# A change to a kernel

A Trainium2 kernel in raw Bass. Each change is traced through the code before it is run; then its result is given, and at the end why.

## The inputs

From the reference program:

~~~python
kernel_name = 'mk_conv_seq_d2_conv_nchw512_r2_c64233'
~~~

The reference program's inputs, by name, type and shape:

~~~text
x: float32 [8, 256, 48, 48]
L0_conv_Wk: float32 [256, 256]
L0_conv_bk: float32 [256]
L0_conv_Wq: float32 [256, 256]
L0_conv_bq: float32 [256]
L0_conv_Wv: float32 [256, 256]
L0_conv_bv: float32 [256]
L0_conv_Wp: float32 [256, 256]
L0_conv_bp: float32 [256]
L1_conv_w_qkv: float32 [768, 256]
L1_conv_w_dw: float32 [768, 1, 5, 5]
L1_conv_w_pw: float32 [96, 8, 8]
L1_conv_w_proj: float32 [256, 512]
L1_conv_bn_gamma: float32 [256]
L1_conv_bn_beta: float32 [256]
~~~

## The kernel

This version passes the check below. Parts that the changes do not touch are left out, as marked.

~~~python
from contextlib import ExitStack
import concourse.bass as bass
from concourse import mybir
from concourse.alu_op_type import AluOpType as ALU
ACT = mybir.ActivationFunctionType
F32 = mybir.dt.float32
F32R = mybir.dt.float32r
AX = mybir.AxisListType
P = 128
NIMG, C, H, W = 8, 256, 48, 48
HW = H * W
CT = C // P
CHUNK = 8 * W
NCH = HW // CHUNK
HEADS0, HD0 = 8, 32
PAIR = 2 * P
NPAIR = HW // PAIR
DIM, SCALE5 = 8, 5
NU = 6
# ... lines 20 to 22 left out
NG = 8
PY, PX = H // 2, W // 4
PLANE = PY * PX
ROW = PX + 1
PADDED = (PY + 1) * ROW
COLUMNS = (2, 3, 0, 1)
NB = 16
# ... lines 30 to 34 left out
XPART = HW // 4
DT, AG = -(-NG * PADDED // P), HW // (2 * P)
DG = -(-DT // 2)
QPAD = DT * P
REST = 2 * QPAD + 3 * HALF + 2 * HW + HB * PLANE + 2 * (P + 1) - 4 * CT * HW
PRODUCTS = ((0, 0, 0), (0, 1, 0), (2, 0, 1), (2, 1, 1))
SEG = (0, None, DG, 2 * DG)
NTR = 2 * DG
SPIN = HW // 2
SPINS = [[lane // 16 * 16 + 2 * k + lane % 2 for lane in range(32)] for k in range(DIM)]
def slot_of(product):
    _, source, half = PRODUCTS[product]
    return 2 * source + half
def wait_count(eng, sem, value):
    if isinstance(value, int) and value <= 0:
        return
    eng.wait_ge(sem, value)
def settle(eng, value):
    return value if isinstance(value, int) else eng.snap(value)
def image_of(array, i):
    return array[i] if isinstance(i, int) else array[bass.ds(i, 1)].rearrange("o p c t -> p (o c) t")
def cut(array, *shapes):
    pieces, first = [], 0
    for shape in shapes:
        size = 1
        for n in shape:
            size *= n
        names = "abc"[:len(shape)]
        pieces.append(array[:, first:first + size].rearrange(
# ... lines 64 to 70 stand in the diff
        def ps(name, shape):
            return ctx.enter_context(nc.psum_tensor(name, shape, F32))
        xs = sb("xs", [P, 2, CT, HW])
        xhi = sb("xhi", [P, 2, CT, HW], F32R)
        xlo = sb("xlo", [P, 2, CT, HW], F32R)
        wkqv = sb("wkqv", [P, CT, 3 * C])
        whi = sb("whi", [P, CT, 3 * C], F32R)
        wlo = sb("wlo", [P, CT, 3 * C], F32R)
        wp = sb("wp", [P, CT, C])
        bqv = sb("bqv", [P, 2, C])
        bkp = sb("bkp", [P, 2, CT])
        ident = sb("ident0", [P, P])
        mask32 = sb("mask32", [P, P])
        keys = sb("keys", [P, CT, HW])
        nmax = sb("nmax", [P, CT])
        ksum = sb("ksum", [P, CT])
        rk = sb("rk", [P, CT])
        vT = sb("vT", [P, HW // P, C])
        ekT = sb("ekT", [P, 2, 2, C])
        ctxm = sb("ctxm", [P, CT, P])
        qs = sb("qs", [P, NPAIR, 2, HEADS0, HD0])
        qmx = sb("qmx", [P, 2, 2 * HEADS0])
        qsm = sb("qsm", [P, 2, 2 * HEADS0])
        qrc = sb("qrc", [P, 2, 2 * HEADS0])
        mthi = sb("mthi", [P, CT, C], F32R)
        mtlo = sb("mtlo", [P, CT, C], F32R)
        qnhi = sb("qnhi", [P, 2, CT, PAIR], F32R)
        qnlo = sb("qnlo", [P, 2, CT, PAIR], F32R)
        kx = ps("kx", [P, 2, 512])
        qv = ps("qv", [P, 4, 512])
        ep = ps("ep", [P, 2, 512])
        def ebank(n):
# ... lines 103 to 116 stand in the diff
        PIECES = 4
        PIECE = HW // PIECES
        x_first = [sem(f"l0_x_first{s}") for s in range(PIECES)]
        def piece(array, par, s):
            return array[:, par, :, s * PIECE:(s + 1) * PIECE]
        def split_input(eng, par, it):
            eng.wait_ge(x_in[1 - par], (it + 1) * 16)
            return 1 - par
        block = ctx.enter_context(nc.Block())
        @block.sync
        def _(sp):
            sp.dma_start(wkqv[:], dram["wkqv"]).then_inc(wkqv_in, 16)
            for s in range(PIECES):
                sp.dma_start(piece(xs, 0, s), dram["x"][0][:, :, s * PIECE:(s + 1) * PIECE]).then_inc(x_first[s], 16)
# ... lines 131 to 136 stand in the diff
                    stored = settle(sp, (it + 1) * 16)
                    here = settle(sp, 2 * it + par)
                    there = settle(sp, 2 * it + par + 2)
                    sp.wait_ge(x1_done, written)
                    sp.dma_start(image_of(dram["x1"], here),
# ... lines 142 to 153 stand in the diff
            pe.wait_ge(w_lo, 1)
            def product3(out, left, right, start, stop):
                (lhi, llo), (rhi, rlo) = left, right
                nc.tensor.matmul(out, lhi, rhi, start=start, stop=False, skip_group_check=True)
                nc.tensor.matmul(out, lhi, rlo, start=False, stop=False, skip_group_check=True)
                return nc.tensor.matmul(out, llo, rhi, start=False, stop=stop, skip_group_check=True)
            def image(n, par):
                def x_part(kc, first, size):
                    return tuple(x[:, par, kc, first:first + size] for x in (xhi, xlo))
                def w_part(kc, first, size):
                    return tuple(w[:, kc, first:first + size] for w in (whi, wlo))
                def key_group(g):
                    m, c = g // NCH, g % NCH
                    if n == 0 and m == 0:
                        pieces = -(-(c + 1) * CHUNK // PIECE)
                        pe.wait_ge(hi_ready, pieces)
                        pe.wait_ge(lo_ready, pieces)
                    if g < 2:
                        wait_count(pe, x1_done, n * NPAIR - 1 + g)
                    else:
                        pe.wait_ge(k_freed, n * NK + g - 1)
                    for kc in range(CT):
                        mm = product3(kx[:, (g + 1) % 2, :CHUNK], w_part(kc, m * P, P), x_part(kc, c * CHUNK, CHUNK),
                                      kc == 0, kc == CT - 1)
                    mm.then_inc(k_filled, 1)
                def token_major(g):
# ... lines 180 to 183 left out
                    for t in range(2):
                        for kc in range(CT):
                            mm = product3(qv[:, 2 * (g % 2) + t, :], x_part(kc, (2 * g + t) * P, P),
                                          w_part(kc, C, 2 * C), kc == 0, kc == CT - 1)
                    mm.then_inc(qv_filled, 1)
                def turn_keys(g):
                    if g == 0:
                        pe.wait_ge(exp_done, (n + 1) * CT)
# ... lines 192 to 199 left out
                def context(g):
                    pe.wait_ge(e_freed, n * NE + g + 1)
                    pe.wait_ge(v_done, n * NPAIR + g + 1)
                    if g == 0:
                        pe.wait_ge(k_freed, (n + 1) * NK)
# ... lines 205 to 238 left out
                if n:
                    pe.wait_ge(hi_ready, (n + 1) * PIECES)
                    pe.wait_ge(lo_ready, (n + 1) * PIECES)
                for g in range(NK):
                    key_group(g)
                if n == 0:
                    pe.wait_ge(w_in, 16 * NW)
# ... lines 246 to 267 left out
            for it in range(1, NIMG // 2):
# ... lines 269 to 271 left out
        def _(act):
            act.wait_ge(wkqv_in, 16)
            nc.scalar.copy(whi[:], wkqv[:]).then_inc(w_hi, 1)
            def high(par, s):
                nc.scalar.copy(piece(xhi, par, s), piece(xs, par, s)).then_inc(hi_ready, 1)
# ... lines 277 to 279 left out
            act.wait_ge(w_in, 16 * NW)
            def image(n, par, it, nxt):
                def exponentials(g):
                    act.wait_ge(e_filled, n * NE + g + 1)
                    wait_count(act, ctx_step, n * NPAIR + g - 1)
                    nc.scalar.copy(ekT[:, g % 2], ebank(g)).then_inc(e_freed, 1)
# ... lines 286 to 289 left out
                for g in range(NK):
                    m, c = g // NCH, g % NCH
                    act.wait_ge(k_filled, n * NK + g + 1)
                    nc.scalar.activation(keys[:, m, c * CHUNK:(c + 1) * CHUNK], kx[:, (g + 1) % 2, :CHUNK],
                                         ACT.Identity, bias=bkp[:, 0, m:m + 1]).then_inc(k_freed, 1)
                wait_count(act, rk_ready, n)
                for m in range(CT):
                    act.wait_ge(nmax_ready, n * CT + m + 1)
                    nc.scalar.activation(keys[:, m, :], keys[:, m, :], ACT.Exp, bias=nmax[:, m:m + 1],
                                         accum_out=ksum[:, m:m + 1]).then_inc(exp_done, 1)
                for g in range(NPAIR):
# ... lines 301 to 303 left out
                    if nxt and 3 <= g < 3 + PIECES:
                        if g == 3:
                            wait_count(act, qv_filled, n * NPAIR)
# ... lines 307 to 309 left out
                def queries(g):
                    act.wait_ge(e_filled, n * NE + NPAIR + g + 1)
                    wait_count(act, x_filled, n * NPAIR + (g - 1 if g >= 2 else 0))
                    nc.scalar.copy(qnhi[:, g % 2], ebank(NPAIR + g)).then_inc(e_freed, 1)
# ... lines 314 to 326 left out
            for it in range(1, NIMG // 2 - 1):
                for par in range(2):
                    image(2 * it + par, par, it, True)
            for par in range(2):
                image(NIMG - 2 + par, par, NIMG // 2 - 1, par == 0)
        @block.gpsimd
        def _(pool):
            def low(n, par, s):
                pool.wait_ge(hi_ready, n * PIECES + s + 1)
                nc.gpsimd.tensor_tensor(piece(xlo, par, s), piece(xs, par, s), piece(xhi, par, s).bitcast(F32),
                                        ALU.subtract).then_inc(lo_ready, 1)
# ... lines 338 to 348 left out
            for it in range(1, NIMG // 2 - 1):
                for par in range(2):
                    image(2 * it + par, par, True)
            for par in range(2):
                image(NIMG - 2 + par, par, par == 0)
        @block.vector
        def _(dve):
            dve.wait_ge(w_hi, 1)
            nc.vector.tensor_tensor(wlo[:], wkqv[:], whi[:].bitcast(F32), ALU.subtract).then_inc(w_lo, 1)
            for s in range(PIECES):
                dve.wait_ge(hi_ready, s + 1)
                nc.vector.tensor_tensor(piece(xlo, 0, s), piece(xs, 0, s), piece(xhi, 0, s).bitcast(F32),
                                        ALU.subtract).then_inc(lo_ready, 1)
            dve.wait_ge(w_in, 16 * NW)
            def image(n, par):
                def values(g):
                    dve.wait_ge(qv_filled, n * NPAIR + g + 1)
# ... lines 366 to 369 left out
                def shift_q(g):
# ... lines 371 to 379 left out
                    nc.vector.tensor_tensor(qh, qh, qmx[:, g % 2].rearrange("p (h o) -> p h o", o=1).to_broadcast(
                        [P, 2 * HEADS0, HD0]), ALU.subtract).then_inc(q_shifted, 1)
# ... lines 382 to 388 left out
                def low_q(g):
                    dve.wait_ge(e_freed, n * NE + NPAIR + g + 1)
                    wait_count(dve, x_filled, n * NPAIR + (g - 1 if g >= 2 else 0))
                    nc.vector.tensor_tensor(qnlo[:, g % 2], ebank(NPAIR + g), qnhi[:, g % 2].bitcast(F32),
                                            ALU.subtract).then_inc(qnlo_ready, 1)
# ... lines 394 to 401 left out
                wait_count(dve, exp_done, n * CT)
                for m in range(CT):
                    dve.wait_ge(k_freed, n * NK + (m + 1) * NCH)
                    nc.vector.tensor_reduce(nmax[:, m:m + 1], keys[:, m, :], AX.X, ALU.max,
                                            negate=True).then_inc(nmax_ready, 1)
# ... lines 407 to 412 left out
                dve.wait_ge(exp_done, (n + 1) * CT)
# ... lines 414 to 416 left out
                dve.wait_ge(ctx_step, (n + 1) * NPAIR)
                nc.vector.tensor_tensor(ctxm[:], kx[:, 0, 0:CT * P].rearrange("p (h k) -> p h k", h=CT),
                                        mask32[:].rearrange("p (o k) -> p o k", o=1).to_broadcast([P, CT, P]),
                                        ALU.mult).then_inc(ctx_masked, 1)
                low_q(0)
                low_q(1)
                dve.wait_ge(rk_ready, n + 1)
                for h in range(CT):
                    dve.wait_ge(mthi_ready, n * CT + h + 1)
                    nc.vector.scalar_tensor_tensor(out=mtlo[:, h], in0=mbank(h), scalar=rk[:, h:h + 1],
                                                   in1=mthi[:, h].bitcast(F32), op0=ALU.mult, op1=ALU.subtract
                                                   ).then_inc(mtlo_ready, 1)
                for g in range(NPAIR):
                    if 1 <= g < NPAIR - 1:
                        low_q(g + 1)
                    add_x(g)
            for par in range(2):
                image(par, par)
# ... lines 435 to 441 stand in the diff
        def ps(name, shape):
            return ctx.enter_context(nc.psum_tensor(name, shape, F32))
        whi = sb("w1hi", [P, CT, NU, P], F32R)
        wlo = sb("w1lo", [P, CT, NU, P], F32R)
        wproj = sb("wproj", [P, 4, C])
        taps = sb("taps", [P, 2, NB, DIM + KROWS * NG])
        wc = sb("wc", [P, NB, KROWS, DIM, NG])
        ident = sb("ident1", [P, P])
        mask8 = sb("mask8", [P, 2, P])
        headsel = sb("headsel", [P, 2, 2, 32])
# ... lines 452 to 458 stand in the diff
        dsel = sb("dsel", [P, 4, 2, 32])
        mt = sb("mt1", [P, 4, C])
        rhi = sb("rhi", [P, 2, CHUNK], F32R)
        rlo = sb("rlo", [P, 2, CHUNK], F32R)
        spun = sb("spun", [P, 2, SPIN])
        sums = sb("sums", [P, 2, DIM])
        vkd = sb("vkd", [P, 2, DIM + 1])
        pj = ps("pj", [P, 2, 512])
        cv = ps("cv", [P, 2, 512])
# ... lines 468 to 486 stand in the diff
        NDEN = NCH // 2
        NLAY = 16
        Y_CHUNKS = {1: (0, 1), 2: (2, 3), 3: (4, 5)}
        SPREADS = {(0, 5): range(0, 2), (0, 6): range(2, 5), (0, 7): range(5, 8),
                   **{(1, j): range(8 + 2 * j, 10 + 2 * j) for j in range(NG)}}
        spread_raw = stage.rearrange("p h j n -> p (h j n)")[:, 0:8 * P].rearrange("p (c j h) -> p c j h", c=2, j=4)
        def inner(b, plane):
            first = plane * PADDED + ROW
            return qpad[:, b, first:first + WINDOW].rearrange("p (r c) -> p r c", c=ROW)[
                :, :, (0 if plane % 4 >= 2 else 1):(PX if plane % 4 >= 2 else PX + 1)]
        def ring(n, h):
            return (2 * n + h) % 3
        def ring_at(n, h):
            return ((2 * n + h) // 3 + 1) * 16
        def x_part(array, s):
            return array[:, :, s * XPART:(s + 1) * XPART]
        def laid_at(i, u):
            return (NU // 2 * i + u // 2 + 1) * NLAY
        def tiles_of(p, g):
            return range(min(2, DT - 2 * g) if PRODUCTS[p][1] == 0 else 2)
        def raw_slot(p):
            return 1 if p == 2 else 0
        def groups_of(p):
            return DG if PRODUCTS[p][1] == 0 else AG
        def bc_bank(i, k):
            return (cv if i is last_image and k % 4 >= 2 else tr)[:, k % 2]
        def y_bank(k):
            return (cv if k % 4 < 2 else tr)[:, k % 2]
        def shares(groups, first, last):
            return [range(groups * max(0, min(c, last) - first) // (last - first),
                          groups * max(0, min(c + 1, last) - first) // (last - first)) for c in range(NG)]
        def unit_at(i, u):
            return (i, u) if u < NU else (i + 1, u - NU)
# ... lines 520 to 529 stand in the diff
            def replicate(i, u):
                n = i * NU + u
                sp.wait_ge(pj_freed, (n + 1) * NG)
                if n >= 2:
                    for h in range(2):
                        sp.wait_ge(rep_in[ring(n - 2, h)], ring_at(n - 2, h))
                sp.dma_start(dram["padded"][u % 2].rearrange("l p n -> p l n"),
                             qpad[:, u % 2, 0:NG * PADDED].rearrange("p (l n) -> p l n", l=NG)
                             ).then_inc(padded_out[u % 2], 16)
                replica(i, u, 0)
            def replica(i, u, h):
                n = i * NU + u
                size = HB * PADDED + ROW - 1 if h == 0 else HB * PADDED - 1
                sp.wait_ge(padded_out[u % 2], (n // 2 + 1) * 16)
                if 2 * n + h >= 3:
                    sp.wait_ge(cv_filled, (n - 1) * NG + (4 if h else 0))
                rows = dram["padded"][u % 2]
                sp.dma_start(rep[:, ring(n, h), 0:size], bass.AP(
                    rows.tensor, rows.offset + h * HB * PADDED, [[NB * PADDED, P // 2], [1, 2], [1, size]])).then_inc(rep_in[ring(n, h)], 16)
            def lay_store(i, u, halves=range(2)):
                for h in halves:
                    sp.wait_ge(cv_freed, i * (NU * NG) + u * NG + 4 * (h + 1))
                    wait_count(sp, lay_done[u % 2][h], laid_at(i, u - 2))
                    sp.dma_start(dram["phases"][u % 2, 4 * h:4 * h + 4].rearrange("j p n -> p j n"), stage[:, h]
                                 ).then_inc(lay_stored[u % 2][h], 16)
            def lay_load(i, u):
                part, half = PARTS[u], HALVES[u]
                dst = kva[:, part - 1] if part else q[:, 2 + half]
# ... lines 558 to 563 stand in the diff
                    sp.wait_ge(lay_stored[u % 2][h], laid_at(i, u))
                    sp.dma_start(dst[h:P:2], dram["phases"][u % 2, 4 * h:4 * h + 4].rearrange(
                        "j (k o) n -> (j k) (o n)", o=NG)).then_inc(lay_done[u % 2][h], 16)
            def image(i, nxt):
                for u in range(NU):
                    if u + 2 < NU or nxt:
                        ahead, v = unit_at(i, u + 2)
                        sp.wait_ge(wc_ready, 2 * (i * NU + u) + 2)
                        sp.dma_start(taps[:, v % 2], dram["taps"][v]).then_inc(taps_in[v % 2], 16)
                    lay_store(i, u, [0])
                    if u + 1 < NU or nxt:
                        replica(*unit_at(i, u + 1), 1)
                    lay_store(i, u, [1])
                    if u == 3:
                        lay_load(i, 2)
                    if u != 2:
                        lay_load(i, u)
                    if u == 3:
                        sp.wait_ge(pj_filled, i * (NU * NG) + NU * NG)
                        sp.dma_start(x1[:], dram["x1"][i + 1 if nxt else i]).then_inc(x_in if nxt else x_again, 16)
# ... lines 584 to 588 left out
            def store_y(at, chunks):
                span = slice(chunks[0] * CHUNK, (chunks[-1] + 1) * CHUNK)
                sp.dma_start(image_of(dram["y"], at)[:, :, span], q[:, 2:4, span]).then_inc(y_out, 16)
            replicate(0, 0)
            replica(0, 0, 1)
            replicate(0, 1)
            for i in range(NIMG):
                image(i, i + 1 < NIMG)
            sp.wait_ge(y_out, 16 * len(Y_CHUNKS) * (NIMG - 1))
            sp.wait_ge(cv_filled, NIMG * NU * NG)
            for u in (NU - 2, NU - 1):
                for h in range(2):
                    sp.wait_ge(lay_done[u % 2][h], laid_at(NIMG - 1, u))
            sp.wait_ge(tr_filled, NIMG * NTR + AG)
            sp.wait_ge(vkd_ready, 2 * NIMG - 1)
            sp.wait_ge(dsel_ready, 4 * NIMG)
            sp.wait_ge(q_copied, 2 * NIMG)
            for n, (y, x, loaded) in enumerate(early):
                sp.dma_start(y, dram["y"][n]).then_inc(loaded, 16)
                if x is not None:
# ... lines 609 to 616 stand in the diff
                        pe.wait_ge(xlo_ready, 4 * i + c // 2 + 1)
                    g = i * (NU * NG) + u * NG + c
                    wait_count(pe, pj_freed, g - 1)
                    for kc in range(CT):
                        high, low = (a[:, kc, c * PLANE:(c + 1) * PLANE] for a in (xhi[:], xlo[:]))
                        nc.tensor.matmul(pj[:, c % 2, :PLANE], whi[:, kc, u, :], high, start=(kc == 0), stop=False)
                        nc.tensor.matmul(pj[:, c % 2, :PLANE], whi[:, kc, u, :], low, start=False, stop=False)
                        mm = nc.tensor.matmul(pj[:, c % 2, :PLANE], wlo[:, kc, u, :], high, start=False, stop=(kc == CT - 1))
                    mm.then_inc(pj_filled, 1)
            def convolve(i, u, j):
                if j == 0:
                    pe.wait_ge(rep_in[ring(i * NU + u, 0)], ring_at(i * NU + u, 0))
                if j == 4:
                    pe.wait_ge(rep_in[ring(i * NU + u, 1)], ring_at(i * NU + u, 1))
                if j % 4 == 0:
                    pe.wait_ge(wc_ready, 2 * (i * NU + u) + j // 4 + 1)
                wait_count(pe, cv_freed, i * (NU * NG) + u * NG + j - 1)
                if 2 <= u <= 4 and j == 0:
                    wait_count(pe, y_freed, 2 * NCH * i - (10, 6, 2)[u - 2])
                for dy in range(KROWS):
                    for b in range(2):
                        first = (2 * (j % 4) + b) * PADDED + dy * ROW
                        window = rep[:, ring(i * NU + u, j // 4), first:first + WINDOW].rearrange("p (r c) -> p r c", c=ROW)[:, :, 0:PX]
# ... lines 640 to 643 left out
            def product(i, p, groups):
                u, source, _ = PRODUCTS[p]
                base = i * NTR + SEG[p]
                last = groups_of(p) - 1
                def step(g):
                    pe.wait_ge(tr_freed, base + g + 1)
                    if g == 0:
                        wait_count(pe, vk_freed, 2 * i + (p + 1) // 2)
                        pe.wait_ge(ones_set, 1)
# ... lines 653 to 656 left out
                for g in groups:
                    if g == 0 and source == 0:
                        pe.wait_ge(pj_freed, i * (NU * NG) + (u + 2) * NG)
# ... lines 660 to 666 left out
                    for t in tiles_of(p, g):
                        for kv in range(2):
                            first = (2 * g + t) * P
                            src = (kva if source else qpad)[:, kv, first:first + P]
# ... lines 671 to 720 left out
            def output(i, chunks, u):
# ... lines 722 to 725 left out
                for c in chunks:
                    for m in range(CT):
                        k = 2 * c + m
                        if c >= chunks[0] + 2:
# ... lines 730 to 772 left out
                        turn_product(i, 0)
                    if u == 3:
                        project_product(i, 0)
            project(0, 0)
            project(0, 1)
            pe.wait_ge(w_in, 16 * NW)
            pe.wait_ge(spread_ready, 1)
            image(0, False, True)
            for i in range(1, NIMG - 1):
                image(i, True, True)
            image(NIMG - 1, True, False)
            turn_product(last_image, 3)
            project_product(last_image, 3)
            denominators(last_image, 0)
            denominators(last_image, 1)
            spread_out(last_image, range(8))
            denominators(last_image, 2)
            spread_out(last_image, range(8, 4 * NCH))
            output(last_image, range(NCH), None)
# ... lines 792 to 803 stand in the diff
                    act.wait_ge(padded_out[u % 2], (NU // 2 * i + u // 2) * 16)
                    if u in (0, 1):
                        act.wait_ge(tr_filled, i * NTR)
                    if u in (2, 3):
                        act.wait_ge(tr_filled, i * NTR + DG)
                    if u in (4, 5):
                        act.wait_ge(tr_filled, (i + 1) * NTR)
                    if u == 0 or u == 1:
                        wait_count(act, q_copied, 2 * (i - 1) + u + 1)
                for c in chunks:
                    act.wait_ge(pj_filled, i * (NU * NG) + u * NG + c + 1)
                    nc.scalar.copy(inner(u % 2, c), pj[:, c % 2, :PLANE].rearrange("p (r c) -> p r c", c=PX)
                                   ).then_inc(pj_freed, 1)
# ... lines 817 to 822 stand in the diff
                    op = nc.scalar.activation(
                        q[:, HALVES[u], l * PLANE:(l + 2) * PLANE].rearrange("p (l r c) -> p l r c", l=2, r=PY),
                        pair.rearrange("p l (r c) -> p l r c", c=ROW)[:, :, :, 0:PX], ACT.Relu)
                op.then_inc(q_copied, 1)
            def convolve(i, u, j):
                if j % 4 == 0:
                    wait_count(act, lay_stored[(u - 1) % 2][j // 4], laid_at(i, u - 1))
                act.wait_ge(cv_filled, i * (NU * NG) + u * NG + j + 1)
                nc.scalar.activation(stage[:, j // 4, j % 4], cv[:, j % 2, :PLANE], ACT.Copy if PARTS[u] == 2 else ACT.Relu
                                     ).then_inc(cv_freed, 1)
            def product(i, p, groups):
                base = i * NTR + SEG[p]
                for g in groups:
                    act.wait_ge(tr_filled, base + g + 1)
                    wait_count(act, vk_step, base + (g - 1 if g >= 2 else 0))
                    bank = tr[:, g % 2, :].rearrange("p (x t c) -> p x t c", x=2, t=2)
                    n = len(tiles_of(p, g))
                    if PRODUCTS[p][1] == 0:
                        nc.scalar.activation(kvT[:, g % 2, 0, 0:n, 0:P], bank[:, 0, 0:n], ACT.Relu)
                        nc.scalar.copy(kvT[:, g % 2, 1, 0:n, 0:P], bank[:, 1, 0:n]).then_inc(tr_freed, 1)
                    else:
                        nc.scalar.copy(kvT[:, g % 2, :, :, 0:P], bank).then_inc(tr_freed, 1)
                    if g == groups_of(p) - 1:
                        act.wait_ge(vk_step, base + groups_of(p))
                        wait_count(act, dsel_ready, 4 * i + 1 if p == 3 else 4 * (i - 1) + p + 1)
                        nc.scalar.copy(vkraw[:, raw_slot(p), :], vk[:, 0:P + 1]).then_inc(vk_freed, 1)
            def round_reciprocals(i, d):
                act.wait_ge(r_ready, i * NDEN + d + 1)
                wait_count(act, bc_filled, 4 * NCH * i + (8 if d == 2 else 0))
                nc.scalar.copy(rhi[:, d % 2, :], rcp[:, (d % 2) * CHUNK:(d % 2 + 1) * CHUNK]).then_inc(rhi_ready, 1)
            def turn_product(i, p):
                act.wait_ge(sa_filled, 4 * i + p + 1)
                nc.scalar.copy(vkmT[:, p % 2, :], ao[:, 0:P]).then_inc(sa_freed, 1)
            def project_product(i, p):
# ... lines 857 to 859 left out
                nc.scalar.copy(mt[:, slot_of(p), :], ao[:, P:P + C]).then_inc(sb_freed, 1)
            def output(i, chunks):
                for c in chunks:
                    for m in range(CT):
                        act.wait_ge(y_filled, 2 * NCH * i + 2 * c + 2)
                        nc.scalar.copy(q[:, 2 + m, c * CHUNK:(c + 1) * CHUNK], y_bank(2 * c + m)[:, :CHUNK]
# ... lines 866 to 910 left out
            act.wait_ge(w_in, 16 * NW)
            nc.scalar.copy(spread[:], spread_raw).then_inc(spread_ready, 1)
            image(0, False, True)
            for i in range(1, NIMG - 1):
                image(i, True, True)
            image(NIMG - 1, True, False)
# ... lines 917 to 922 left out
        def _(pool):
            nc.gpsimd.memset(rep[:, :, HB * PADDED:], 0.0)
            nc.gpsimd.memset(qpad[:], 0.0).then_inc(zeroed, 1)
            nc.gpsimd.memset(kvT[:, :, 1, :, P:P + 1], 1.0).then_inc(ones_set, 1)
            pool.wait_ge(w_in, 16 * NW)
# ... lines 928 to 944 left out
            def weights(i, u, halves=range(2)):
                for h in halves:
# ... lines 947 to 956 left out
                    op.then_inc(wc_ready, 1)
            def attend(i, ds):
                for d in ds:
                    pool.wait_ge(rhi_ready, i * NDEN + d + 1)
                    wait_count(pool, bc_filled, 4 * NCH * i + (8 if d == 2 else 0))
                    nc.gpsimd.tensor_tensor(rlo[:, d % 2, :], rcp[:, (d % 2) * CHUNK:(d % 2 + 1) * CHUNK],
                                            rhi[:, d % 2, :].bitcast(F32), ALU.subtract).then_inc(rlo_ready, 1)
            weights(0, 0)
            for i in range(NIMG):
                if i:
                    masked(i - 1, 3)
                weights(i, 1, [0])
                if i:
                    attend(i - 1, [0])
                weights(i, 1, [1])
                if i:
                    attend(i - 1, [1, 2])
                weights(i, 2)
                masked(i, 0)
                weights(i, 3)
                masked(i, 1)
                weights(i, 4)
                masked(i, 2)
                weights(i, 5)
                if i != last_image:
                    weights(i + 1, 0)
            masked(last_image, 3)
            attend(last_image, range(NDEN))
# ... lines 985 to 997 stand in the diff
                if share[0] == 0:
                    for u in (PRODUCTS[p][0], PRODUCTS[p][0] + 1):
                        for h in range(2):
                            dve.wait_ge(lay_done[u % 2][h], laid_at(i, u))
                def turn(t):
                    piece = slice(t // DIM * SPIN, (t // DIM + 1) * SPIN)
                    wait_count(dve, spun_summed, first + t - 1)
                    nc.vector.stream_shuffle(spun[:, t % 2], vc[:, piece], SPINS[t % DIM]).then_inc(spun_ready, 1)
                def add(t):
                    piece = slice(t // DIM * SPIN, (t // DIM + 1) * SPIN)
                    out = (sums[:, 0] if t < DIM else sums[:, 1])[:, t % DIM:t % DIM + 1]
                    dve.wait_ge(spun_ready, first + t + 1)
                    nc.vector.scalar_tensor_tensor(out=spun[:, t % 2], in0=kc[:, piece], scalar=1.0, in1=spun[:, t % 2],
                                                   op0=ALU.mult, op1=ALU.mult, accum_out=out).then_inc(spun_summed, 1)
                for t in share:
                    if t == 0:
                        turn(0)
                    if t + 1 < 16:
                        turn(t + 1)
                    add(t)
                if share[-1] == 15:
                    wait_count(dve, dsel_ready, 4 * (i - 1) + p + 1)
                    nc.vector.tensor_reduce(vkd[:, p // 2, DIM:DIM + 1], kc, AX.X, ALU.add)
                    dve.wait_ge(spun_summed, first + 16)
# ... lines 1022 to 1035 left out
            def statistics(i, chunks):
                for c in chunks:
# ... lines 1038 to 1040 left out
            def bnst_at(i, m, c):
                if isinstance(i, int):
                    return bnst[:, m, i, c, :]
                return bnst[:, m, bass.ds(i, 1), c, :].rearrange("p o s -> p (o s)")
# ... lines 1045 to 1065 left out
            for i in range(1, NIMG):
# ... lines 1067 to 1073 left out
def phase_out(nc, dram, sem, bnst, q, x1, early, x_again):
    with ExitStack() as ctx:
        def sb(name, shape):
            return ctx.enter_context(nc.sbuf_tensor(name, shape, F32))
        xb = sb("xb", [P, 2, CT, HW])
# ... lines 1079 to 1086 left out
        g_in, stat, root, load0, load4, scaled, summed, store0, store1, store2, store3, store4 = (
            sem(f"out_{n}") for n in
            "g_in stat root load0 load4 scaled summed store0 store1 store2 store3 store4".split())
        y_third, _, load3 = early[2]
        buffers = ((q[:, 2:4, :], x1[:], load0), *early[:2], (y_third, xb[:, 0], load3), (q[:, 0:2, :], xb[:, 1], load4))
        store = (store0, store1, store2, store3, store4)
        NB = len(buffers)
        order = (NIMG - 1, *range(NIMG - 1))
        block = ctx.enter_context(nc.Block())
        @block.sync
        def _(sp):
            sp.dma_start(gb[:], dram["gb"]).then_inc(g_in, 16)
            for k in range(len(early), NIMG):
# ... lines 1100 to 1102 left out
                if k > len(early):
                    sp.dma_start(y, dram["y"][order[k]]).then_inc(loaded, 16)
                sp.dma_start(x, dram["x1"][order[k]]).then_inc(loaded, 16)
        @block.scalar
        def _(act):
            def store_out(k):
                act.wait_ge(summed, k + 1)
                act.dma_start(dram["out"][order[k]], buffers[k % NB][0]).then_inc(store[k % NB], 16)
# ... lines 1111 to 1113 left out
            for k in range(NIMG):
                y, _, loaded = buffers[k % NB]
# ... lines 1116 to 1122 left out
            store_out(NIMG - 1)
            for r in range(NB):
                act.wait_ge(store[r], 16 * len(range(r, NIMG, NB)))
        @block.vector
        def _(dve):
# ... lines 1128 to 1132 left out
            for m in range(CT):
                step(nc.vector.bn_aggr(agg[:, m], bnst[:, m].rearrange("p i c s -> p (i c s)")))
            step(nc.vector.tensor_scalar(ve[:], agg[:, :, 1], EPS_BN, None, ALU.add))
            dve.wait_ge(root, 1)
            dve.wait_ge(g_in, 16)
            step(nc.vector.reciprocal(r0[:], rt[:]))
            step(nc.vector.tensor_tensor(t0[:], r0[:], r0[:], ALU.mult))
            step(nc.vector.tensor_tensor(t0[:], t0[:], ve[:], ALU.mult))
            step(nc.vector.tensor_scalar(t0[:], t0[:], -0.5, 1.5, ALU.mult, ALU.add))
            step(nc.vector.tensor_tensor(r0[:], r0[:], t0[:], ALU.mult))
            step(nc.vector.tensor_tensor(sc[:], r0[:], gb[:, 0], ALU.mult))
            step(nc.vector.tensor_tensor(t0[:], agg[:, :, 0], sc[:], ALU.mult))
            nc.vector.tensor_tensor(sh[:], gb[:, 1], t0[:], ALU.subtract).then_inc(stat, 1)
            for k in range(NIMG):
                y, x, _ = buffers[k % NB]
                dve.wait_ge(scaled, k + 1)
                if k == 0:
                    dve.wait_ge(x_again, 16)
                nc.vector.tensor_tensor(y, y, x, ALU.add).then_inc(summed, 1)
def build(nc, dram):
    with ExitStack() as ctx:
# ... lines 1154 to 1160 stand in the diff
        y_third = nc.alloc_sbuf_tensor_at("y_third", [P, CT, HW], F32, offset=nc.sbuf_base)
        xhi = ctx.enter_context(nc.sbuf_tensor("x1hi", [P, CT, HW], F32R))
        work = ctx.enter_context(nc.sbuf_tensor("work", [P, 4 * CT * HW + REST + 2 * CHUNK], F32))
        x_again = sem("out_x_again")
# ... lines 1165 to 1171 stand in the diff
    a = {n: np.ascontiguousarray(v) for n, v in inputs.items()}
    def columns(v, parts):
        return v.reshape(parts, P).T
    out = {}
    x = a["x"].reshape(NIMG, CT, P, PY, 2, PX, 4)[..., list(COLUMNS)]
    out["x"] = x.transpose(0, 2, 1, 4, 6, 3, 5).reshape(NIMG, P, CT, HW)
    wkqv = np.concatenate([a["L0_conv_Wk"].T, a["L0_conv_Wq"].T, a["L0_conv_Wv"].T], 1)
    out["wkqv"] = wkqv.reshape(CT, P, 3 * C).transpose(1, 0, 2)
    out["wp"] = a["L0_conv_Wp"].T.reshape(CT, P, C).transpose(1, 0, 2)
    out["bqv"] = np.broadcast_to(np.stack([a["L0_conv_bq"], a["L0_conv_bv"]]), (P, 2, C))
    out["bkp"] = np.stack([columns(a["L0_conv_bk"], CT), columns(a["L0_conv_bp"], CT)], 1)
    rows = np.array([[3 * DIM * h + DIM * PARTS[u] + d for h in range(16 * HALVES[u], 16 * HALVES[u] + 16)
                      for d in range(DIM)] for u in range(NU)])
    by_dim = rows.reshape(NU, NB, DIM).transpose(0, 2, 1).reshape(NU, P)
    wq = a["L1_conv_w_qkv"][by_dim]
    out["wqkv"] = wq.transpose(2, 0, 1).reshape(CT, P, NU, P).transpose(1, 0, 2, 3)
    pw = a["L1_conv_w_pw"][rows[:, ::DIM] // DIM]
    pwe = np.broadcast_to(pw.transpose(3, 0, 1, 2)[:, None], (NG, DIM, 2, NU, NB, DIM)).reshape(P, NU, NB, DIM)
    dw = a["L1_conv_w_dw"].reshape(-1, SCALE5, SCALE5)[rows].reshape(NU, NB, DIM, SCALE5, SCALE5)
# ... lines 1191 to 1216 left out
def kernel(**inputs):
# ... lines 1218 to 1221 left out
    arrays, dram = {}, {}
    for name, a in layouts(inputs).items():
        arrays[f"in_{name}"] = a
        dram[name] = nc.dram_tensor(f"in_{name}", a.shape, mybir.dt.from_np(a.dtype), kind="ExternalInput").ap()
    for name in ("x1", "y"):
        dram[name] = nc.dram_tensor(f"scratch_{name}", (NIMG, P, CT, HW), F32).ap()
    dram["padded"] = nc.dram_tensor("scratch_padded", (2, NG, P, PADDED), F32).ap()
    dram["phases"] = nc.dram_tensor("scratch_phases", (2, NG, P, PLANE), F32).ap()
    dram["out"] = nc.dram_tensor("out_0", (NIMG, P, CT, HW), F32, kind="ExternalOutput").ap()
    build(nc, dram)
    r = _run(nc, [arrays], core_ids=[0])
    got = r.results[0]["out_0"]
    got = got.reshape(NIMG, P, CT, 2, 4, PY, PX)[:, :, :, :, [COLUMNS.index(k) for k in range(4)]]
    return _np.ascontiguousarray(got.transpose(0, 2, 1, 5, 3, 6, 4)).reshape(NIMG, C, H, W)
~~~

## The check

Each version is built for the chip and then run in the instruction-level simulator with its race detector on. The run must end, and the outputs must be finite and agree with the reference within bounds. A version can fail by a data race, a semaphore race, a deadlock, NaN or inf, wrong values, a read of memory that it has not written, or a refusal by the build. The simulator fills memory that was never written with NaN and refuses most reads of bytes that still belong to an earlier tile.

## Change 1, to the kernel above

~~~diff
--- before.py
+++ after.py
@@ -64,7 +64,7 @@
             f"p ({' '.join(names)}) -> p {' '.join(names)}", **{k: n for k, n in zip(names, shape)}))
         first += size
     return pieces
-def phase_l0(nc, dram, sem):
+def phase_l0(nc, dram, sem, ahead, x_out):
     with ExitStack() as ctx:
         def sb(name, shape, dtype=F32):
             return ctx.enter_context(nc.sbuf_tensor(name, shape, dtype))
@@ -103,14 +103,14 @@
             return ep[:, n % 2, :].rearrange("p (t c) -> p t c", t=2)
         def mbank(h):
             return kx[:, 1, 0:C] if h == 0 else qv[:, 2, 0:C]
-        (w_in, wkqv_in, w_hi, w_lo, x_in0, x_in1, x_out0, x_out1, hi_ready, lo_ready, k_filled, k_freed, nmax_ready, exp_done,
+        (w_in, wkqv_in, w_hi, w_lo, x_in0, x_in1, hi_ready, lo_ready, k_filled, k_freed, nmax_ready, exp_done,
          qv_filled, v_done, q_added, e_filled, e_freed, ctx_step, ctx_masked, rk_ready, m_filled, mthi_ready, mtlo_ready, qnlo_ready, q_maxed,
          q_shifted, q_exp, q_summed, q_recip, q_ready, x_filled, x1_done) = (
             sem(f"l0_{n}") for n in (
-                "w_in wkqv_in w_hi w_lo x_in0 x_in1 x_out0 x_out1 hi_ready lo_ready k_filled k_freed nmax_ready exp_done "
+                "w_in wkqv_in w_hi w_lo x_in0 x_in1 hi_ready lo_ready k_filled k_freed nmax_ready exp_done "
                 "qv_filled v_done q_added e_filled e_freed ctx_step ctx_masked rk_ready m_filled mthi_ready mtlo_ready qnlo_ready q_maxed "
                 "q_shifted q_exp q_summed q_recip q_ready x_filled x1_done").split())
-        x_in, x_out = (x_in0, x_in1), (x_out0, x_out1)
+        x_in = (x_in0, x_in1)
         NW = 5
         NE = 2 * NPAIR
         NK = CT * NCH
@@ -131,6 +131,8 @@
             for dst, name in ((wp, "wp"), (bqv, "bqv"), (bkp, "bkp"), (ident, "ident"), (mask32, "mask32")):
                 sp.dma_start(dst[:], dram[name]).then_inc(w_in, 16)
             sp.dma_start(xs[:, 1], dram["x"][1]).then_inc(x_in[1], 16)
+            x1_first, wqkv1, x1_in, w1_in = ahead
+            sp.dma_start(wqkv1[:], dram["wqkv"]).then_inc(w1_in, 16)
             for it in range(0, NIMG // 2 - 1):
                 for par in range(2):
                     written = settle(sp, (2 * it + par + 1) * NPAIR)
@@ -142,12 +144,12 @@
                                  xs[:, par]).then_inc(x_out[par], 16)
                     sp.wait_ge(x_out[par], stored)
                     sp.dma_start(xs[:, par], image_of(dram["x"], there)).then_inc(x_in[par], 16)
+            sp.wait_ge(qv_filled, (NIMG - 1) * NPAIR)
+            sp.dma_start(x1_first[:], dram["x1"][0]).then_inc(x1_in, 16)
             for par in range(2):
                 n = NIMG - 2 + par
                 sp.wait_ge(x1_done, (n + 1) * NPAIR)
                 sp.dma_start(dram["x1"][n], xs[:, par]).then_inc(x_out[par], 16)
-            for par in range(2):
-                sp.wait_ge(x_out[par], 16 * NIMG // 2)
         @block.tensor
         def _(pe):
             pe.wait_ge(w_hi, 1)
@@ -435,7 +437,7 @@
             for it in range(1, NIMG // 2):
                 for par in range(2):
                     image(2 * it + par, par)
-def phase_l1(nc, dram, sem, bnst, q, x1, xhi, xlo, work, early, x_again):
+def phase_l1(nc, dram, sem, bnst, q, x1, xhi, xlo, work, early, x_again, ahead, x_stored):
     with ExitStack() as ctx:
         def sb(name, shape, dtype=F32):
             return ctx.enter_context(nc.sbuf_tensor(name, shape, dtype))
@@ -452,7 +454,7 @@
         spread = sb("spread", [P, 2, 4, P], F32R)
         qpad, rep, kva, stage, vkraw = cut(work, (2, QPAD), (3, HB * PADDED + ROW), (2, HW), (2, HB // 2, PLANE), (2, P + 1))
         rcp = work[:, 4 * CT * HW + REST:4 * CT * HW + REST + 2 * CHUNK]
-        wqkv = kva.rearrange("p t n -> p (t n)")[:, 0:CT * NU * P].rearrange("p (k u m) -> p k u m", k=CT, u=NU)
+        x1_first, wqkv, x_in, w_first = ahead
         kvT = sb("kvT", [P, 2, 2, 2, P + 1])
         vkm = sb("vkm", [P, 2, P])
         vkmT = sb("vkmT", [P, 2, P])
@@ -468,19 +470,19 @@
         tr = ps("tr", [P, 2, 512])
         vk = ps("vk", [P, 512])
         ao = ps("ao", [P, 512])
-        (w_in, w_first, taps_in0, taps_in1, x_in, zeroed, ones_set, wc_ready, pj_filled, pj_freed,
+        (w_in, taps_in0, taps_in1, zeroed, ones_set, wc_ready, pj_filled, pj_freed,
          padded_out0, padded_out1, cv_filled, cv_freed, lay_stored0, lay_stored1, lay_stored2, lay_stored3, lay_done0, lay_done1, lay_done2, lay_done3, spun_ready, spun_summed, vkd_ready, tr_filled, tr_freed, vk_step, vk_freed,
          vkm_ready, dsel_ready, sa_filled, sa_freed, sb_filled, sb_freed, den_filled, den_freed, r_ready,
          bc_filled, bc_freed, q_copied, rhi_ready, rlo_ready, spread_ready, y_filled, y_freed, bn_done, y_out) = (
             sem(f"l1_{n}") for n in (
-                "w_in w_first taps_in0 taps_in1 x_in zeroed ones_set wc_ready pj_filled pj_freed "
+                "w_in taps_in0 taps_in1 zeroed ones_set wc_ready pj_filled pj_freed "
                 "padded_out0 padded_out1 cv_filled cv_freed lay_stored0 lay_stored1 lay_stored2 lay_stored3 lay_done0 lay_done1 lay_done2 lay_done3 spun_ready spun_summed vkd_ready tr_filled tr_freed vk_step vk_freed "
                 "vkm_ready dsel_ready sa_filled sa_freed sb_filled sb_freed den_filled den_freed r_ready "
                 "bc_filled bc_freed q_copied rhi_ready rlo_ready spread_ready y_filled y_freed bn_done y_out").split())
         taps_in = (taps_in0, taps_in1)
         padded_out = (padded_out0, padded_out1)
         rep_in = [sem(f"l1_rep_in{r}") for r in range(3)]
-        w_split, xhi_ready, xlo_ready = sem("l1_w_split"), sem("l1_xhi_ready"), sem("l1_xlo_ready")
+        w_split, w_rest, xhi_ready, xlo_ready = sem("l1_w_split"), sem("l1_w_rest"), sem("l1_xhi_ready"), sem("l1_xlo_ready")
         lay_stored, lay_done = ((lay_stored0, lay_stored1), (lay_stored2, lay_stored3)), ((lay_done0, lay_done1), (lay_done2, lay_done3))
         NFIRST, NW = 1, 5
         last_image = NIMG - 1
@@ -520,10 +522,8 @@
         block = ctx.enter_context(nc.Block())
         @block.sync
         def _(sp):
-            sp.dma_start(wqkv[:], dram["wqkv"]).then_inc(w_first, 16)
             for u in range(2):
                 sp.dma_start(taps[:, u], dram["taps"][u]).then_inc(taps_in[u], 16)
-            sp.dma_start(x1[:], dram["x1"][0]).then_inc(x_in, 16)
             sp.dma_start(spread_raw, dram["spread"]).then_inc(w_in, 16)
             for dst, name in ((wproj, "wproj"), (ident, "ident"), (mask8, "mask8"), (headsel, "headsel")):
                 sp.dma_start(dst[:], dram[name]).then_inc(w_in, 16)
@@ -558,6 +558,8 @@
                 if part:
                     wait_count(sp, vkd_ready, 2 * i + (1 if u >= 2 else 0))
                 else:
+                    for stored in x_stored:
+                        sp.wait_ge(stored, 16 * NIMG // 2)
                     wait_count(sp, y_out, 16 * len(Y_CHUNKS) * i)
                     wait_count(sp, bn_done, 2 * NCH * i)
                 for h in range(2):
@@ -609,8 +611,9 @@
                     sp.dma_start(x, dram["x1"][n]).then_inc(loaded, 16)
         @block.tensor
         def _(pe):
-            pe.wait_ge(w_split, 2)
             def project(i, u, chunks=range(NG)):
+                if i == 0 and chunks[0] == 0:
+                    pe.wait_ge(w_split if u < 2 else w_rest, 2)
                 for c in chunks:
                     if u == 0 and c % 2 == 0:
                         pe.wait_ge(xhi_ready, 4 * i + c // 2 + 1)
@@ -792,12 +795,13 @@
         @block.scalar
         def _(act):
             act.wait_ge(w_first, 16 * NFIRST)
-            nc.scalar.copy(whi[:], wqkv).then_inc(w_split, 1)
+            nc.scalar.copy(whi[:, :, 0:2], wqkv[:, :, 0:2]).then_inc(w_split, 1)
             def high(i, s):
                 act.wait_ge(x_in, 16 * (i + 1))
-                nc.scalar.copy(x_part(xhi, s), x_part(x1, s)).then_inc(xhi_ready, 1)
+                nc.scalar.copy(x_part(xhi, s), x_part(x1 if i else x1_first, s)).then_inc(xhi_ready, 1)
             for s in range(4):
                 high(0, s)
+            nc.scalar.copy(whi[:, :, 2:], wqkv[:, :, 2:]).then_inc(w_rest, 1)
             act.wait_ge(zeroed, 1)
             def project(i, u, chunks=range(NG)):
                 if chunks[0] == 0 and not (isinstance(i, int) and i == 0 and u < 2):
@@ -817,6 +821,9 @@
             def copy_queries(i, u):
                 act.wait_ge(pj_freed, i * (NU * NG) + (u + 1) * NG)
                 wait_count(act, y_filled, 2 * NCH * i)
+                if i == 0:
+                    for stored in x_stored:
+                        act.wait_ge(stored, 16 * NIMG // 2)
                 for l in range(0, NG, 2):
                     first = l * PADDED + ROW + (0 if l % 4 >= 2 else 1)
                     pair = qpad[:, u % 2, first:first + 2 * PADDED].rearrange("p (l n) -> p l n", l=2)[:, :, 0:WINDOW]
@@ -985,13 +992,15 @@
         @block.vector
         def _(dve):
             dve.wait_ge(w_split, 1)
-            nc.vector.tensor_tensor(wlo[:], wqkv, whi[:].bitcast(F32), ALU.subtract).then_inc(w_split, 1)
+            nc.vector.tensor_tensor(wlo[:, :, 0:2], wqkv[:, :, 0:2], whi[:, :, 0:2].bitcast(F32), ALU.subtract).then_inc(w_split, 1)
             def low(i, parts):
                 for s in parts:
                     dve.wait_ge(xhi_ready, 4 * i + s + 1)
-                    nc.vector.tensor_tensor(x_part(xlo, s), x_part(x1, s), x_part(xhi, s).bitcast(F32),
+                    nc.vector.tensor_tensor(x_part(xlo, s), x_part(x1 if i else x1_first, s), x_part(xhi, s).bitcast(F32),
                                             ALU.subtract).then_inc(xlo_ready, 1)
             low(0, range(4))
+            dve.wait_ge(w_rest, 1)
+            nc.vector.tensor_tensor(wlo[:, :, 2:], wqkv[:, :, 2:], whi[:, :, 2:].bitcast(F32), ALU.subtract).then_inc(w_rest, 1)
             def spin(i, p, share):
                 first = (2 * i + p // 2) * 16
                 kc, vc = kva[:, 0], kva[:, 1]
@@ -1154,7 +1163,12 @@
         def sem(name):
             return ctx.enter_context(nc.semaphore(name))
         bnst = ctx.enter_context(nc.sbuf_tensor("bnst", [P, CT, NIMG, NCH, 6], F32))
-        phase_l0(nc, dram, sem)
+        first = -(-nc.sbuf_base // 32) * 32
+        x1_first = nc.alloc_sbuf_tensor_at("x1_first", [P, CT, HW], F32, offset=first + 2 * CT * HW * 4)
+        wqkv = nc.alloc_sbuf_tensor_at("wqkv1", [P, CT, NU, P], F32, offset=nc.sbuf_top - CT * NU * P * 4)
+        ahead = (x1_first, wqkv, sem("l1_x_in"), sem("l1_w_first"))
+        x_stored = (sem("l0_x_out0"), sem("l0_x_out1"))
+        phase_l0(nc, dram, sem, ahead, x_stored)
         q = ctx.enter_context(nc.sbuf_tensor("q", [P, 4, HW], F32))
         x1 = ctx.enter_context(nc.sbuf_tensor("x1", [P, CT, HW], F32))
         xlo = nc.alloc_sbuf_tensor_at("x1lo", [P, CT, HW], F32R, offset=nc.sbuf_base - CT * HW * 4)
@@ -1165,7 +1179,7 @@
         parts = cut(work, *[(CT, HW)] * 4)
         early = ((parts[0], parts[1], sem("out_load1")), (parts[2], parts[3], sem("out_load2")),
                  (y_third[:], None, sem("out_load3")))
-        phase_l1(nc, dram, sem, bnst, q, x1, xhi, xlo, work, early, x_again)
+        phase_l1(nc, dram, sem, bnst, q, x1, xhi, xlo, work, early, x_again, ahead, x_stored)
         phase_out(nc, dram, sem, bnst, q, x1, early, x_again)
 def layouts(inputs):
     import numpy as np
~~~

### Trace

1. The hunks, in order.
- `phase_l0` takes `ahead` and `x_out`; `x_out0/1` leave its list and become `x_stored` in `build`.
- L0 sync: new DMA `wqkv1 <- dram["wqkv"]` on `w1_in`.
- L0 sync: wait on `qv_filled`, new DMA `x1_first <- dram["x1"][0]` on `x1_in`; the closing `x_out` waits go.
- `phase_l1`: `wqkv` no longer aliases `kva`; `x_in` and `w_first` come from `ahead`; new `w_rest`.
- L1 sync: the first loads of `wqkv` and `x1` go; `lay_load` waits on `x_stored` before writing `q`.
- L1 PE, ACT, DVE: the weight split is cut into units 0:2 (`w_split`) and 2: (`w_rest`); image 0 reads `x1_first`; `copy_queries` waits on `x_stored`.
- `build`: `x1_first` and `wqkv1` at fixed offsets.

2. Addresses. CT·HW·4 = 2·2304·4 = 18432 bytes, called U. With `first` the aligned base after `bnst`:
- L0: `xs` takes first+0 to 2U, `xhi` 2U to 4U with par 0 in 2U to 3U, `xlo` 4U to 6U.
- `x1_first` sits at first+2U and is U long, so it lies on `xhi[:, 0]`.
- L1: `q` (4·2304·4 = 2U) lies on `xs`, with `q[:, 0:2]` on `xs[:, 0]` and `q[:, 2:4]` on `xs[:, 1]`. `x1` takes 2U to 3U, the same bytes as `x1_first`; `x1lo`, at `sbuf_base` minus U, falls on those bytes too. `x1hi` starts at 3U.

3. Does the load into `x1_first` overwrite `xhi[:, 0]` while L0 still reads it? Image 6 is the last with par 0. NPAIR = 2304/256 = 9, so the wait is `qv_filled >= 63`. `token_major` adds one per g, nine per image, so 63 is the last group of image 6. PE reads `xhi` through `x_part` in `key_group` and `token_major`, and the key groups come first. The Trainium skill, page "TensorE: Matmul & The Clock Gate", states that matmuls start and end in program order, so 63 covers both. The pool's `low` reads `xhi[:, 0]` and raises `lo_ready`, which PE awaits at `(n + 1) * PIECES` before image 6. ACT's last write to par 0 precedes `hi_ready`, awaited likewise. `image(7, 1, 3, False)` splits nothing further. The line `sp.wait_ge(qv_filled, (NIMG - 1) * NPAIR)` closes this.

4. Is `dram["x1"][0]` written by then? It is stored at it = 0, par = 0, and SP waits `x_out[0] >= 16` straight after. The source is complete. `x1_in` reaches 16 with this one DMA; the next increment comes at u == 3 of image 0, giving 32 for `high(1, s)`, the same counts as before.

5. Does `wqkv1` overlap L0 tensors? Its size is 2·6·128·4 = 6144 bytes at the top of SBUF, loaded at the start of L0. L0 in bytes: `xs`, `xhi`, `xlo` 110592; three weight tensors 18432; `wp` and `bqv` 4096; identity and mask 1024; `keys`, `vT`, `qs` 55296; `ekT` 4096; `ctxm` 1024; `mthi`, `mtlo` 4096; `qnhi`, `qnlo` 8192; small ones about 430; `bnst` 2·8·6·6·4 = 2304. The sum is about 209580. If the base already lies above a 16 KiB scratch, about 212,800 bytes are usable and the top 6144 begin at about 206,700. The last L0 tensor `qnlo` would then span about 205480 to 209580 and overlap `wqkv1` by some 2.8 KiB. Whether the scratch is reserved depends on the construction of `nc`, in the lines left out of `kernel`. With the full 229376 bytes there is ample room. The point stays open.

6. What does `dram["wqkv"]` hold? In `layouts`:
- `out["wkqv"] = wkqv.reshape(CT, P, 3 * C)...` is the L0 weight, shape [128, 2, 768].
- `out["wqkv"] = wq.transpose(2, 0, 1).reshape(CT, P, NU, P)...` is the L1 weight, shape [128, 2, 6, 128].
The new DMA names `"wqkv"` into a [P, CT, NU, P] tensor, so name and shape agree.

7. Overlap of `wqkv1` with L1 tensors. It is read until the two `w_rest` increments. L1's last tensors are `spun` (2·1152·4 = 9216 bytes), `sums` and `vkd`. `spun` is first written in `spin`, on DVE after the `wlo[:, :, 2:]` subtraction and behind the `lay_done` waits, which depend on PE work of unit 2 or later for the products that spin, and PE awaits `w_rest >= 2` there. The total cannot be formed, since HALF, HB and KROWS are left out.

8. The split semaphores. `w_split`: ACT makes it 1, DVE waits for 1 and makes it 2, PE waits for 2 at `project(0, 0)` and `project(0, 1)`. `w_rest` runs the same way, PE waiting at u = 2 to 5 when `chunks[0] == 0`. ACT's second copy depends only on `w_first >= 16` and, through `high`, on `x_in >= 16`, so there is no cycle. An empty `chunks` at i == 0 would make `chunks[0]` raise; `shares` can yield empty ranges, but the calls of `project` inside `image` are left out, and ACT's `project` indexes `chunks[0]` already. ACT's second copy writes `whi[:, :, 2:]`, disjoint from its neighbours' `xhi` parts.

9. The removed waits, `x_out[par] >= 64`. They kept three things behind the final stores of `xs` to `dram["x1"][6]` and `[7]`.
- Writes to `q`, which lies on `xs`. `lay_load` with part 0 now waits for both semaphores at 64 (16·8//2, four stores each). `copy_queries` does so at i == 0. ACT's `output` writes `q[:, 2 + m]` after `y_filled`, which follows attention on the queries and so those waits.
- Reads of `dram["x1"][6]` and `[7]`. They are issued by SP at i = 5 and 6. SP has passed `lay_load` of a query unit in image 0 long before, with the waits at 64.
- Other L1 tensors on `xs`: none, `q` fills 0 to 2U exactly. `y_third` starts at 3U.
Each dependence has its line.

10. Reads under the new name. `high(0, s)` reads `x1_first` after `x_in >= 16`; `low(0, ...)` reads it after `xhi_ready`. The DMA of step 3 wrote those bytes under that name. If `x1lo` shares them, the DVE writes part s after ACT's copy of part s, ordered by `xhi_ready >= s + 1`, and the operation is elementwise in place. The reload `x1 <- dram["x1"][1]` waits `pj_filled >= 48`, the end of all projections of image 0, which followed `xlo_ready`. No printed line reads `x1` for image 0. Does L0 read `xhi[:, 0]` after the load? Image 7 uses par 1 only.

11. Weighing. The printed lines close the load over `xhi[:, 0]`, the removed store waits and the split semaphores. The riskiest new access among them is the DMA into `x1_first`, closed by `sp.wait_ge(qv_filled, (NIMG - 1) * NPAIR)`. The open risk is step 5: should `sbuf_top` leave only 208 KiB, `qnlo` would overwrite part of `wqkv1`, and a race or refused read would follow. That rests on an unseen line, so the forecast is a pass with real doubt.

Verdict before the run: it passes the check (chance of passing: 57 in 100).

### Result

The version passed the check. It also gave the right result on a Trainium2 chip.

## Why change 1 passed

A near version read memory that it had not written, or went out of bounds:

~~~text
RuntimeError: Attempt to read data for sbuf tensor x1 (id: 36) accessed memory that's potentially conflicting with
  - x1_first_49 (line 1167, 
~~~

From that version to this one:

~~~diff
--- before.py
+++ after.py
@@ -455,5 +455,5 @@
         qpad, rep, kva, stage, vkraw = cut(work, (2, QPAD), (3, HB * PADDED + ROW), (2, HW), (2, HB // 2, PLANE), (2, P + 1))
         rcp = work[:, 4 * CT * HW + REST:4 * CT * HW + REST + 2 * CHUNK]
-        _, wqkv, x_in, w_first = ahead
+        x1_first, wqkv, x_in, w_first = ahead
         kvT = sb("kvT", [P, 2, 2, 2, P + 1])
         vkm = sb("vkm", [P, 2, P])
@@ -799,5 +799,5 @@
             def high(i, s):
                 act.wait_ge(x_in, 16 * (i + 1))
-                nc.scalar.copy(x_part(xhi, s), x_part(x1, s)).then_inc(xhi_ready, 1)
+                nc.scalar.copy(x_part(xhi, s), x_part(x1 if i else x1_first, s)).then_inc(xhi_ready, 1)
             for s in range(4):
                 high(0, s)
@@ -997,5 +997,5 @@
                 for s in parts:
                     dve.wait_ge(xhi_ready, 4 * i + s + 1)
-                    nc.vector.tensor_tensor(x_part(xlo, s), x_part(x1, s), x_part(xhi, s).bitcast(F32),
+                    nc.vector.tensor_tensor(x_part(xlo, s), x_part(x1 if i else x1_first, s), x_part(xhi, s).bitcast(F32),
                                             ALU.subtract).then_inc(xlo_ready, 1)
             low(0, range(4))
~~~

The rule is the simulator's, as the check states it and the near version's message shows it: most reads, under another tensor's name, of bytes still belonging to one tensor are refused.

The new DMA `sp.dma_start(x1_first[:], dram["x1"][0]).then_inc(x1_in, 16)` writes image 0 under the name `x1_first`, at `first + 2 * CT * HW * 4`, 36864 bytes past `first`. `q` is 4·2304·4 = 36864 bytes, so `x1` lies on those bytes. The change removes the load `x1[:] <- dram["x1"][0]`, which in the passing kernel wrote them under `x1` before any read. The first printed write under `x1` is now the reload at `u == 3`.

The near version discarded the name (`_, wqkv, x_in, w_first = ahead`) and read `x_part(x1, s)` in `high(0, s)` and `low(0, ...)`. The message names `x1` against `x1_first_49`; the refused instruction is likely the copy in `high(0, 0)`. The passing version reads `x1 if i else x1_first` in both places. The addresses coincide, so the near version would likely have read the right data on a chip (not run).

The load over `xhi[:, 0]` is held by `sp.wait_ge(qv_filled, (NIMG - 1) * NPAIR)`, value 63, the last `token_major` group of image 6.

The trace in hindsight. Step 10 decided it: image 0 is read as `x1_first`, the name the DMA wrote; step 3 closed the overwrite at 63. Step 9 is false in "They are issued by SP at i = 5 and 6": at i = 7 the `x_again` reload reads `dram["x1"][7]` too, and `phase_out` reads `dram["x1"][6]` at k = 7 (`order[7]` is 6); the same waits cover both. The pass settles step 5's doubt: its 209580 bytes recount, and no race or refused read arose on `wqkv1`. It settles step 8's empty `chunks` too. Steps 3, 7 and 9 leaned on left-out lines: uses of `xhi` and `low`, the order of `spin`, and `output`.

To carry over. When a load is moved into a fixed-offset alias of a later tensor, check that every read before the next write under the later name uses the alias, and that the load waits for the last reader of the tensor it overlays.
